# A change to a kernel

A Trainium2 kernel in Tile. Each change is traced through the code before it is run; then its result is given, and at the end why.

## The inputs

From the reference program:

~~~python
kernel_name = 'mk_seq_preln_d2_jaxref_r8_7c1e3d'
~~~

The reference program's inputs, by name, type and shape:

~~~text
L0_attn_x: float32 [8, 512, 256]
L0_attn_Wq: float32 [256, 256]
L0_attn_Wk: float32 [256, 64]
L0_attn_Wv: float32 [256, 64]
L0_attn_Wo: float32 [256, 256]
L0_ffn_router_w: float32 [32, 256]
L0_ffn_w_gate: float32 [32, 256, 96]
L0_ffn_w_up: float32 [32, 256, 96]
L0_ffn_w_down: float32 [32, 96, 256]
L1_attn_w_qkv: float32 [256, 768]
L1_attn_b_qkv: float32 [768]
L1_attn_w_out: float32 [256, 256]
L1_attn_b_out: float32 [256]
L1_ffn_gate_w: float32 [16, 256]
L1_ffn_w1: float32 [16, 176, 256]
L1_ffn_w2: float32 [16, 256, 176]
L1_ffn_w3: float32 [16, 176, 256]
L1_ffn_sw1: float32 [352, 256]
L1_ffn_sw2: float32 [256, 352]
L1_ffn_sw3: float32 [352, 256]
~~~

## The kernel

This version passes the check below. Parts that the changes do not touch are left out, as marked.

~~~python
from contextlib import ExitStack
import concourse.bass as bass
import concourse.tile as tile
from concourse import mybir
from concourse._compat import with_exitstack
F32 = mybir.dt.float32
BF16 = mybir.dt.bfloat16
I32 = mybir.dt.int32
U32 = mybir.dt.uint32
AF = mybir.ActivationFunctionType
ALU = mybir.AluOpType
AX = mybir.AxisListType
ENG = mybir.EngineType
P = 128
NB, T, D = 8, 512, 256
NT = T // P
ND = D // P
H, HKV, DH = 16, 4, 16
NG = 4
NCK = H // NG
# ... lines 21 to 27 left out
SPLIT = (4, 6)
# ... lines 29 to 60 left out
BANKS = [[0], [1, 3], [2]]
QOFF = {0: (0, 0), 1: (1, 0), 3: (1, 3 * P), 2: (2, 0)}
NGAP = NCK * len(BANKS)
LEAST = (0.0, 1.6, 1.2)
SUM_LO, SUM_HI = 1e-20, 1e30
def segments(n, inner, width):
    out, at, end = [], n * P, min((n + 1) * P, width)
    while at < end:
        e = at // inner
        stop = min(end, (e + 1) * inner)
        out.append((e, at - n * P, stop - n * P))
        at = stop
# ... lines 73 to 88 left out
):
    nc = tc.nc
    PSUM = bass.MemoryType.PSUM
    cpool = ctx.enter_context(tc.tile_pool(name="const", bufs=1, reuse_waits="tile"))
    xpool = ctx.enter_context(tc.tile_pool(name="x", bufs=1, reuse_waits="tile"))
    gpool = ctx.enter_context(tc.tile_pool(name="gate_up", bufs=1, reuse_waits="tile"))
    rpool = ctx.enter_context(tc.tile_pool(name="routes", bufs=NB, reuse_waits="tile"))
# ... lines 96 to 102 left out
    nc.gpsimd.affine_select(
        out=upper16, in_=ones16, pattern=[[1, P]], compare_op=ALU.is_gt, fill=0.0, base=0, channel_multiplier=-1
# ... lines 105 to 114 left out
    nc.gpsimd.affine_select(
        out=causal, in_=ones16, pattern=[[1, P]], compare_op=ALU.is_ge, fill=0.0, base=0, channel_multiplier=-1
# ... lines 117 to 126 left out
    x_after = [drp.tile([NB, P, NT * D], F32, tag=f"x_after{n}", name=f"x_after{n}") for n in range(2)]
# ... lines 128 to 168 left out
    bias1 = cpool.tile([P, BBW], F32, tag="bias1", name="bias1")
    nc.sync.dma_start(out=bias1, in_=b1)
    tpool = ctx.enter_context(tc.tile_pool(name="tiles", bufs=1, reuse_waits="tile"))
    class Layer:
        def __init__(self, n, part, seqs, n_e, k, gu):
            self.n, self.part, self.seqs, self.n_e, self.k, self.gu = n, part, seqs, n_e, k, gu
            self.name = f"{n}{part}"
            self.w_r = rw[:, : ND * E0] if n == 0 else rw[:, ND * E0 :]
            self.cap = len(seqs) * T + P
            self.most_tiles = len(seqs) * T * k // P + n_e
            self.n_tiles = len(seqs) * T * k // P + n_e // 2 + (6 if n_e > 16 else 4)
            name = self.name
            self.width = D + n_e
            self.xg = drp.tile([n_e * self.cap + P, self.width], F32, tag=f"xg{name}", name=f"xg{name}")
            self.yg = drp.tile([self.most_tiles * P, D], F32, tag=f"yg{name}", name=f"yg{name}")
            self.slab = cpool.tile([P, n_e], F32, tag=f"slab{name}", name=f"slab{name}")
            nc.gpsimd.iota(
                self.slab, [[self.cap, n_e]], base=1, channel_multiplier=0, allow_small_or_imprecise_dtypes=True
            )
            self.next = cpool.tile([P, n_e], F32, tag=f"next{name}", name=f"next{name}")
            nc.vector.tensor_copy(self.next, self.slab)
            self.shift = cpool.tile([P, n_e], F32, tag=f"shift{name}", name=f"shift{name}")
            def routes(what, width, dtype):
                return {
                    b: rpool.tile([P, NT, width], dtype, tag=f"{what}{n}", name=f"{what}{n}_{b}") for b in seqs
                }
            self.keys, self.chosen = routes("key", n_e, F32), routes("chosen", n_e, BF16)
        def tiles(self, again):
            return self.most_tiles if again else self.n_tiles
        def group(self, again):
            return f"{'again' if again else 'rows'}{self.name}"
    lays, fines = [], []
    for n, (n_e, k, gu) in enumerate(((E0, K0, GU0), (E1, K1, GU1))):
        parts = (range(SPLIT[n]), range(SPLIT[n], NB))
        lays.append([Layer(n, part, seqs, n_e, k, gu) for part, seqs in enumerate(parts)])
        fine = cpool.tile([P, NCK * NT * NG], F32, tag=f"fine{n}", name=f"fine{n}")
        nc.gpsimd.memset(fine, 1.0)
        fines.append(fine)
    most = max(lay.most_tiles for both in lays for lay in both)
    overs = cpool.tile([1, 4], F32, tag="overs", name="overs")
    numbers = tpool.tile([P, most + 1], F32, tag="numbers", name="numbers")
    nc.gpsimd.iota(numbers, [[1, most + 1]], base=0, channel_multiplier=0, allow_small_or_imprecise_dtypes=True)
    firsts = tpool.tile([1, most], F32, tag="firsts", name="firsts")
    nc.vector.tensor_scalar(firsts, numbers[:1, :most], float(P), None, ALU.mult)
    def lay_of(n, b):
        return lays[n][b >= SPLIT[n]]
    def inverse_root(var, lnp, name):
        v = lnp.tile([P, NT], F32, tag="v", name=f"v_{name}")
        nc.vector.tensor_scalar(v, var, LN_EPS, None, ALU.add)
        bits = lnp.tile([P, NT], I32, tag="bits", name=f"bits_{name}")
        nc.vector.tensor_scalar(bits, v.bitcast(I32), 1, None, ALU.arith_shift_right)
        r = lnp.tile([P, NT], F32, tag="rstd", name=f"rstd_{name}")
        nc.vector.tensor_scalar(r.bitcast(I32), bits, -1.0, float(0x5F3759DF), ALU.mult, ALU.add)
        w = lnp.tile([P, NT], F32, tag="w", name=f"w_{name}")
        for _ in range(3):
            nc.vector.scalar_tensor_tensor(w, r, -0.5, r, ALU.mult, ALU.mult)
            nc.vector.tensor_tensor(w, w, v, ALU.mult)
            nc.vector.scalar_tensor_tensor(r, w, 1.5, r, ALU.add, ALU.mult)
        return r
    def layernorm(x, lnp, name, tag="xn", bufs=1, spare=0, behind=None):
        stats = lnp.tile([P, NT, 6], F32, tag="stats", name=f"stats_{name}")
        mv = lnp.tile([P, NT, 2], F32, tag="mv", name=f"mv_{name}")
        for t in range(NT):
            with tc.issue_after(behind) if behind else ExitStack():
                nc.vector.bn_stats(out=stats[:, t, :], in_=x[:, t, :])
            nc.vector.bn_aggr(out=mv[:, t, :], in_=stats[:, t, :])
        rstd = inverse_root(mv[:, :, 1], lnp, name)
        xn = lnp.tile([P, NT, D + spare], F32, tag=tag, name=f"xn_{name}", bufs=bufs)
        for t in range(NT):
            nc.vector.tensor_scalar(
# ... lines 239 to 247 stand in the diff
            tr = bank(f"xT_{name}_{c}")
            for t in range(NT):
                nc.tensor.transpose(tr[:, t * P : (t + 1) * P], xn[:, t, c * P : (c + 1) * P], ident)
            nc.scalar.copy(xT[:, c, :], tr)
            yield 0.5
        yield -0.6
        return xT
    def ffn_parts(smp, bank):
        def route(n, b, xn, xT, name, again):
            lay = lay_of(n, b)
            n_e, k, group = lay.n_e, lay.k, lay.group(again)
            lg = bank(f"lg_{name}")[:, : NT * n_e].rearrange("p (t e) -> p t e", t=NT)
            for t in range(NT):
                for c in range(ND):
                    nc.tensor.matmul(
                        lg[:, t, :], xT[:, c, t * P : (t + 1) * P], lay.w_r[:, c * n_e : (c + 1) * n_e],
                        start=(c == 0), stop=(c == ND - 1),
                    )
            yield 1.9
            top = smp.tile([P, NT], F32, tag="top", name=f"top_{name}")
            nc.vector.tensor_reduce(top, lg, AX.X, ALU.max)
            spare = 0 if k == 8 else 8
            ev = smp.tile([P, NT, n_e + spare], F32, tag="ev", name=f"ev_{name}")
            if spare:
                nc.vector.memset(ev, -1.0)
            pe = ev[:, :, :n_e]
            nc.vector.tensor_tensor(pe, lg, top.unsqueeze(2).to_broadcast([P, NT, n_e]), ALU.subtract)
            nc.scalar.activation(pe, pe, AF.Exp)
            yield -0.4
            best = smp.tile([P, NT, 8], F32, tag="best", name=f"best_{name}")
            rest = smp.tile([P, NT, n_e + spare], F32, tag="rest", name=f"rest_{name}")
            for t in range(NT):
                nc.vector.max(out=best[:, t, :], in_=pe[:, t, :])
            if spare:
                nc.vector.memset(best[:, :, k:], -1.0)
            for t in range(NT):
                nc.vector.match_replace(
                    out=rest[:, t, :], in_to_replace=best[:, t, :], in_values=ev[:, t, :], imm_value=-2.0
                )
            yield -0.4
            chosen = lay.chosen[b]
            nc.vector.tensor_scalar(chosen, rest[:, :, :n_e], -1.5, None, ALU.is_lt)
            wt = xn[:, :, D : D + n_e]
            nc.vector.tensor_tensor(wt, pe, chosen, ALU.mult)
            den = smp.tile([P, NT], F32, tag="den", name=f"den_{name}")
            nc.vector.tensor_reduce(den, wt if k == K0 else pe, AX.X, ALU.add)
            nc.vector.reciprocal(den, den)
            nc.vector.tensor_tensor(wt, wt, den.unsqueeze(2).to_broadcast([P, NT, n_e]), ALU.mult)
            before = smp.tile([P, NT, n_e], BF16, tag="before", name=f"before_{name}")
            nc.vector.tensor_copy(before[:, 0, :], chosen[:, 0, :])
            for t in range(1, NT):
                nc.vector.tensor_tensor(before[:, t, :], before[:, t - 1, :], chosen[:, t, :], ALU.add)
            yield -0.4
            rk = bank(f"rk_{name}")[:, : (NT + 1) * n_e].rearrange("p (t e) -> p t e", e=n_e)
            for t in range(NT + 1):
                if t < NT:
                    nc.tensor.matmul(rk[:, t, :], upper16, chosen[:, t, :], start=True, stop=(t == 0))
                if t > 0:
                    nc.tensor.matmul(rk[:, t, :], ones16, before[:, t - 1, :], start=(t == NT), stop=True)
            key = lay.keys[b]
            nc.vector.tensor_tensor(
                key, rk[:, :NT, :], lay.next.unsqueeze(1).to_broadcast([P, NT, n_e]), ALU.add
            )
            nc.vector.tensor_tensor(lay.next, lay.next, rk[:, NT, :], ALU.add)
            nc.vector.tensor_tensor(key, key, chosen, ALU.mult)
            keys = smp.tile([P, NT, 8], F32, tag="keys", name=f"keys_{name}")
            for t in range(NT):
                nc.vector.max(out=keys[:, t, :], in_=key[:, t, :])
            rows = rpool.tile([P, NT, k], U32, tag=f"rows{n}", name=f"rows_{name}", bufs=4)
            nc.vector.tensor_scalar(rows, keys[:, :, :k], -1.0, 0.0, ALU.add, ALU.max)
# ... lines 318 to 326 left out
        def shared(w, xT, x, name):
            hs = smp.tile([P, NS, T], F32, tag="hs", name=f"hs_{name}", bufs=1)
            for n in range(NS):
                rows = min(P, IS1 - n * P)
                g, u = bank(f"sg_{name}_{n}"), bank(f"su_{name}_{n}")
                for o, base in ((g, 0), (u, ND * P)):
                    for c in range(ND):
                        at = base + c * P
                        nc.tensor.matmul(
                            o[:rows, :], w[:, n, at : at + rows], xT[:, c, :], start=(c == 0), stop=(c == ND - 1)
# ... lines 337 to 355 left out
    def general_parts(awp, lnp, atp, ptp, smp, bank, vbias1=None):
# ... lines 357 to 366 left out
        def project(w, lo, step, xn, name):
            o = bank(name)
            for c in range(ND):
                at = c * step + lo
                nc.tensor.matmul(o, w[:, at : at + P], xn[:, c, :], start=(c == 0), stop=(c == ND - 1))
            return o
        def project_v(w, lo, step, xn, name):
            o = bank(name).rearrange("p (t f) -> p t f", t=NT)
            for t in range(NT):
                for c in range(ND):
                    at = c * step + lo
                    nc.tensor.matmul(
                        o[:, t, :], xn[:, c, t * P : (t + 1) * P], w[:, at : at + P],
# ... lines 380 to 465 left out
        def attention0(b, w):
            x, name = xs[b], f"a0_{b}"
            xn = yield from turned(layernorm(x, lnp, name), lnp, bank, name)
# ... lines 469 to 488 left out
            for c in range(NCK):
# ... lines 490 to 496 left out
                yield from attend(qT, kT, v1, oT[:, c, :], f"{name}_{c}")
            project_out(w["o"], oT, x, name)
            yield
        def attention1(b, w):
            x, name = xs[b], f"a1_{b}"
            xn = yield from turned(layernorm(x, lnp, name), lnp, bank, name)
            bq, bk = (bias1[:, lo:hi] for lo, hi in (BB["q"], BB["k"]))
            oT = atp.tile([P, NCK, T], F32, tag="oT", name=f"oT_{name}", bufs=1)
            for c in range(NCK):
# ... lines 506 to 515 left out
                yield from attend(qT, kT, v1, oT[:, c, :], f"{name}_{c}", w["strict"])
# ... lines 517 to 519 left out
    class Attention:
        def __init__(self, n, late, ptp, ps, bank, wo, masked=None):
            self.n, self.fine, self.late, self.ptp, self.ps, self.bank, self.wo = n, fines[n], late, ptp, ps, bank, wo
            self.heads, self.otok, self.rec = {}, {}, {}
            self.last = None
            self.masked = masked
        def scores(self, b, c, n, probs):
            js, name = BANKS[n], f"a{self.n}_{b}_{c}_{n}"
# ... lines 528 to 530 left out
            for j in js:
                at = QOFF[j][1]
                for g in range(NG):
                    r = slice(32 * g, 32 * g + 32)
                    nc.tensor.matmul(
                        st[:, g, at : at + T - j * P], kT[r, j * P : (j + 1) * P], qT[r, j * P :],
# ... lines 537 to 541 left out
        def mask(self, n, probs):
            for j in BANKS[n]:
                d = probs[n][:, :, QOFF[j][1] : QOFF[j][1] + P]
                self.masked = nc.vector.tensor_tensor(
                    d, d, causal.unsqueeze(1).to_broadcast([P, NG, P]), ALU.mult
                ).ins
        def products(self, b, c, probs):
            late, name = self.late, f"a{self.n}_{b}_{c}"
            o = self.ps.tile([P, T], F32, tag="o", name=f"o_{name}", bufs=1)
            v1, v_at = self.heads[b](c)[2:]
            for step, j in enumerate((0, 1, 3, 2)):
                n, at = QOFF[j]
                for g in range(NG):
                    nc.tensor.matmul(
                        o[32 * g : 32 * g + 32, j * P :], v1[:, j, v_at + g * (DH + 1) :][:, :32],
                        probs[n][:, g, at : at + T - j * P], start=(step == 0), stop=(step == NT - 1),
                    )
            self.osb = late.tile([P, T], F32, tag="osb", name=f"osb_{name}", bufs=1)
            nc.scalar.copy(self.osb, o)
        def normalize(self, b, c, probs):
            late, name = self.late, f"a{self.n}_{b}_{c}"
            if c == 0:
                self.otok[b] = late.tile([P, NT, NCK, NG, DH], F32, tag="otok", name=f"otok_{name}", bufs=1)
                self.rec[b] = late.tile([P, NCK, NT, NG], F32, tag="rec", name=f"rec_{name}", bufs=2)
            ot = self.bank(f"ot_{name}")
            for t in range(NT):
                nc.tensor.transpose(ot[:, t * P : (t + 1) * P], self.osb[:, t * P : (t + 1) * P], ident)
            ot = ot.rearrange("p (t g d) -> p t g d", t=NT, g=NG)
            rec = self.rec[b][:, c, :, :]
            nc.vector.reciprocal(rec, ot[:, :, :, ONE])
            nc.vector.tensor_tensor(
                self.otok[b][:, :, c, :, :], ot[:, :, :, :DH],
                rec.unsqueeze(3).to_broadcast([P, NT, NG, DH]), ALU.mult,
            )
        def steps(self, b):
            for c in range(NCK):
                probs = {}
                for n in range(len(BANKS)):
                    self.scores(b, c, n, probs)
                    if self.last:
                        (self.products, self.normalize, lambda *_: None)[n](*self.last)
                    yield
                    self.mask(n, probs)
                self.last = (b, c, probs)
        def flush(self):
            self.products(*self.last)
            self.normalize(*self.last)
        def output(self, b, x):
            fine, name = self.fine, f"a{self.n}_{b}"
            recs = self.rec[b].rearrange("p c t g -> p (c t g)")
            nc.vector.scalar_tensor_tensor(fine, recs, 1.0 / SUM_HI, fine, ALU.is_ge, ALU.mult)
            nc.vector.scalar_tensor_tensor(fine, recs, 1.0 / SUM_LO, fine, ALU.is_le, ALU.mult)
            oT = self.late.tile([P, ND, T], F32, tag="oT", name=f"oT_{name}", bufs=1)
            flat = self.otok[b].rearrange("p t c g d -> p t (c g d)")
            for k in range(ND):
                tr = self.bank(f"oT_{name}_{k}")
                for t in range(NT):
                    nc.tensor.transpose(tr[:, t * P : (t + 1) * P], flat[:, t, k * P : (k + 1) * P], ident)
                nc.scalar.copy(oT[:, k, :], tr)
                yield 0.5
            yield -1.0
            for h in range(NT // 2):
                y = self.bank(f"y_{name}_{h}").rearrange("p (t d) -> p t d", t=2)
                for i in range(2):
                    t = 2 * h + i
                    for k in range(ND):
                        nc.tensor.matmul(
                            y[:, i, :], oT[:, k, t * P : (t + 1) * P], self.wo[:, k, :],
                            start=(k == 0), stop=(k == ND - 1),
                        )
                nc.vector.tensor_tensor(x[:, 2 * h : 2 * h + 2, :], x[:, 2 * h : 2 * h + 2, :], y, ALU.add)
                yield 1.75
    class Fill:
# ... lines 615 to 631 stand in the diff
            return max(cost, 0.0)
    def pipeline(att, before, after, t_before, t_after, share, ahead=None):
        def finish(b):
            yield from att.output(b, xs[b])
# ... lines 636 to 666 stand in the diff
        wo = pool.tile([P, ND, D], F32, tag="wo", name="wo")
        lo, _ = cols["o"]
        for c in range(NCK):
            load(
                wo[c % 2 * 64 : c % 2 * 64 + 64, c // 2, :],
                src[:, lo + c * D : lo + (c + 1) * D].rearrange("(g r) f -> g r f", g=NG)[:, :DH, :],
            )
        return wo
    def v_tiles(pool, n, heads, engine):
        tiles = []
        for i in range(n):
            v1 = pool.tile([P, NT, heads * (DH + 1) + 32 - DH - 1], F32, tag="v1", name=f"v1_{i}", bufs=n)
            engine.memset(v1, 1.0)
            tiles.append(v1)
        return tiles
    def v_heads(v1, t, heads):
        return v1[:, t, : heads * (DH + 1)].rearrange("p (h d) -> p h d", d=DH + 1)[:, :, :DH]
    def fast0(awp, lnp, atp, late, ptp, ps, bank):
        ahead = {0: read_x(0, lnp)}
        wq = awp.tile([P, ND, D + 2 * HKV * DH], F32, tag="wqkv", name="wqkv0")
        lo, hi = A0["q"]
        q_in = lnp.tile([P, hi - lo], F32, tag="xT", name="q_in")
        nc.scalar.dma_start(out=q_in, in_=a0[:, lo:hi])
        q_in = q_in.rearrange("p (k m s g r) -> p k m s g r", k=ND, m=2, s=2, g=NG)
        for k in range(ND):
            q_out = wq[:, k, :D].rearrange("p (m g s d) -> p m g s d", m=2, g=NG, s=2)
            for s in range(2):
                nc.vector.tensor_copy(q_out[:, :, :, s, :], q_in[:, k, :, s, :, :DH])
        for n, which in enumerate("kv"):
            lo, hi = A0[which]
            kv_in = awp.tile([P, ND, NG, 32], F32, tag="kv_in", name=f"{which}_in", bufs=1)
            nc.scalar.dma_start(out=kv_in.rearrange("p k g r -> p (k g r)"), in_=a0[:, lo:hi])
            at = D + n * HKV * DH
            nc.vector.tensor_copy(
                wq[:, :, at : at + HKV * DH].rearrange("p k (g d) -> p k g d", g=HKV), kv_in[:, :, :, :DH]
            )
        wo = load_out(late, a0, A0, nc.sync.dma_start)
        turn = []
        for which in ("cos", "sin"):
            lo, hi = A0[which]
            f = awp.tile([DH, T], F32, tag="turnf", name=f"{which}f", bufs=1)
            nc.scalar.dma_start(out=f, in_=a0[:DH, lo:hi])
            tr = bank(f"{which}t")[:, : NT * DH].rearrange("p (t d) -> p t d", t=NT)
            for t in range(NT):
                nc.tensor.transpose(tr[:, t, :], f[:, t * P : (t + 1) * P], ident[:DH, :DH])
            w = awp.tile([P, NT, DH], F32, tag=which, name=f"{which}0")
            nc.vector.tensor_copy(w, tr)
            turn.append(w)
        cos, sin = turn
        v1s = v_tiles(awp, 2, NG, nc.gpsimd)
        n_h = H + HKV
        hf = DH // 2
        att = Attention(0, late, ptp, ps, bank, wo)
        def before(b):
            name = f"a0_{b}"
            yield from load_x(b, lnp, bank, ahead.pop(b))
            if b + 1 < NB:
# ... lines 724 to 730 stand in the diff
            kr = atp.tile([P, NT, NG, 2, DH], F32, tag="kr", name=f"kr_{name}", bufs=1)
            for t in range(NT):
                tok = bank(f"qkv_{name}_{t}")
                for k in range(ND):
                    nc.tensor.matmul(
                        tok[:, : D + 2 * HKV * DH], xn[:, k, t * P : (t + 1) * P], wq[:, k, :],
                        start=(k == 0), stop=(k == ND - 1),
                    )
                qk = tok[:, : n_h * DH].rearrange("p (h d) -> p h d", d=DH)
                a = atp.tile([P, n_h, DH], F32, tag="rota", name=f"rota_{name}_{t}")
                r = atp.tile([P, n_h, DH], F32, tag="rotb", name=f"rotb_{name}_{t}")
                nc.vector.tensor_tensor(a, qk, cos[:, t, :].unsqueeze(1).to_broadcast([P, n_h, DH]), ALU.mult)
                nc.vector.tensor_tensor(
                    r[:, :, :hf], qk[:, :, hf:], sin[:, t, :hf].unsqueeze(1).to_broadcast([P, n_h, hf]), ALU.mult
                )
                nc.vector.tensor_tensor(
                    r[:, :, hf:], qk[:, :, :hf], sin[:, t, hf:].unsqueeze(1).to_broadcast([P, n_h, hf]), ALU.mult
                )
                nc.vector.tensor_tensor(
                    qr[:, t, :].rearrange("p (h d) -> p h d", d=DH), a[:, :H, :], r[:, :H, :], ALU.add
                )
                shape = [P, HKV, 2, DH]
                nc.vector.tensor_tensor(
                    kr[:, t, :, :, :], a[:, H:, :].unsqueeze(2).to_broadcast(shape),
                    r[:, H:, :].unsqueeze(2).to_broadcast(shape), ALU.add,
                )
                nc.vector.tensor_copy(
                    v_heads(v1, t, NG), tok[:, n_h * DH :][:, : HKV * DH].rearrange("p (g d) -> p g d", g=HKV)
                )
                yield 1.4
            qT = atp.tile([P, 2, T], F32, tag="qT", name=f"qT_{name}")
            for m in range(2):
                tr = bank(f"qT_{name}_{m}")
                for t in range(NT):
                    nc.tensor.transpose(tr[:, t * P : (t + 1) * P], qr[:, t, m * P : (m + 1) * P], ident)
                nc.scalar.copy(qT[:, m, :], tr)
                yield 0.5
            kT = atp.tile([P, 2, T], F32, tag="kT", name=f"kT_{name}")
            tr = bank(f"kT_{name}")
            for t in range(NT):
                nc.tensor.transpose(
                    tr[:, t * P : (t + 1) * P], kr[:, t, :, :, :].rearrange("p g s d -> p (g s d)"), ident
                )
            nc.scalar.activation(kT[:, 0, :], tr, AF.Copy, scale=half[:, 0:1])
            nc.vector.tensor_scalar(kT[:, 1, :], tr, half[:, 1:2], None, ALU.mult)
            att.heads[b] = lambda c: (qT[:, c // 2, :], kT[:, c % 2, :], v1, 0)
            yield 0.5
        return att, before
    def weights1(pool):
        w, loads = {}, []
        def load(out, in_):
            loads.append((out, in_))
        for which in "qk":
            w[which] = pool.tile([P, ND, 2, P], F32, tag=f"w{which}", name=f"w{which}1")
            lo, hi = A1[which]
            w_in = a1[:, lo:hi].rearrange("p (k m s g d) -> p k m s g d", k=ND, m=2, s=2, g=NG)
            w_out = w[which].rearrange("p k m (g s d) -> p k m g s d", g=NG, s=2)
            for k in range(ND):
                for m in range(2):
                    for s in range(2):
                        load(w_out[:, k, m, :, s, :], w_in[:, k, m, s, :, :DH])
        w["v"] = wv = pool.tile([P, ND, D], F32, tag="wv", name="wv1")
        lo, hi = A1["v"]
        for k in range(ND):
            load(
                wv[:, k, :].rearrange("p (h d) -> p h d", d=DH),
                a1[:, lo + k * NCK * P : lo + (k + 1) * NCK * P].rearrange("p (h r) -> p h r", h=H)[:, :, :DH],
            )
        w["o"] = load_out(pool, a1, A1, load)
        w["vb"] = vb = pool.tile([P, H, DH], F32, tag="vb", name="vb")
        load(vb, vb1.rearrange("o (h r) -> o h r", h=H)[:, :, :DH].to_broadcast([P, H, DH]))
# ... lines 802 to 806 left out
    def fast1(w, v1s, lnp, atp, late, ptp, ps, bank, last):
        wv, wo, vb, ob, qkb = (w[n] for n in ("v", "o", "vb", "ob", "qkb"))
        att = Attention(1, late, ptp, ps, bank, wo, last)
        def before(b):
            x, name = xs[b], f"a1_{b}"
            xn = layernorm(x, lnp, name, behind=att.masked)
            yield from free()
            xn = yield from turned(xn, lnp, bank, name)
# ... lines 815 to 832 left out
            for m in range(2):
# ... lines 834 to 836 left out
                qT.append(atp.tile([P, T], F32, tag="qT", name=f"qT_{name}_{m}", bufs=3))
# ... lines 838 to 842 left out
                kT.append(atp.tile([P, 2, T], F32, tag="kT", name=f"kT_{name}_{m}", bufs=3))
# ... lines 844 to 850 left out
            att.heads[b] = lambda c: (qT[c // 2], kT[c // 2][:, c % 2, :], v1, c * NG * (DH + 1))
        return att, before
    def tables(lay, small, bank, again, beside=None):
# ... lines 854 to 857 left out
        nc.vector.tensor_tensor(count, lay.next, lay.slab, ALU.subtract)
        ends = small.tile([1, n_e], I32, tag="ends", name=f"ends_{name}", bufs=1)
        nc.vector.tensor_scalar(ends, lay.next[:1, :], -1.0, None, ALU.add)
# ... lines 861 to 873 left out
        first = upto_first[:, P : P + n_e]
        nc.tensor.matmul(first, ntb[:n_e, :], upper[:n_e, :n_e], start=True, stop=True)
        yield 0.5
        nc.vector.tensor_copy(nt[:n_e, 2:3], upto_first[:n_e, 0:1])
        nc.vector.tensor_scalar(lay.shift, first, float(P), 1.0, ALU.mult, ALU.add)
# ... lines 879 to 900 left out
        for lo in range(0, n_e, 8):
            with tc.issue_after(beside.load) if beside else ExitStack():
# ... lines 903 to 906 left out
                at = [bass.ds(end, P) for end in v] + ([slice(n_e * lay.cap, None)] if lo == 0 else [])
                for rows in at:
# ... lines 909 to 912 left out
    class Beside:
        def __init__(self, *items):
# ... lines 915 to 918 left out
            self.last = None
        def add(self, first, last, steps, work):
            self.items.append([first, last, steps, iter(work), 0])
        def step(self, s):
            for item in self.items:
                first, last, steps, work, done = item
                while done < steps * (s + 1 - first) // (last - first):
                    next(work, None)
                    done += 1
                item[4] = done
        def finish(self):
            for item in self.items:
                drain(item[3])
    def experts(n, gu, dn, mp, ps, again, beside):
# ... lines 933 to 940 left out
        def registers(lay, i):
# ... lines 942 to 945 left out
            at = [
                nc.values_load_multi_w_load_instructions(
                    lay.offi[0:1, j, i : min(i + RB, lay.tiles(again))], engines=[eng], min_val=0, max_val=(lay.n_e - 1) * step,
                    skip_runtime_bounds_check_because="an expert's number is at most the last one's",
# ... lines 950 to 952 left out
            for j, (row, *off) in enumerate(zip(v, *at)):
# ... lines 954 to 973 left out
        def gate_up(lay, i):
# ... lines 975 to 977 left out
            if n == 0:
                whole = ps.tile([P, 2, 2 * inner], F32, tag="gu", name=f"gu_{name}_{part}_{i}")
                gus = [whole[:, 0, :], whole[:, 1, :]]
# ... lines 981 to 987 left out
            for j in range(2):
                at = offs[part, i + j][0]
                for c in range(ND):
                    nc.tensor.matmul(
                        gus[j], xT[:, j, c, :], gu[:, bass.ds(at + c * 2 * inner, 2 * inner)],
# ... lines 993 to 997 left out
            if n == 0:
                nc.scalar.activation(h, whole[:, :, :inner], AF.Silu)
# ... lines 1000 to 1002 left out
        def turn_h(lay, i):
# ... lines 1004 to 1010 left out
            beside.last = nc.vector.tensor_copy(hT[: chunks[0][1]], hp[: chunks[0][1]]).ins
            made["hT", part, i] = hT
        def down(lay, i):
# ... lines 1014 to 1016 left out
            for j in range(2):
                at = offs[part, i + j][1]
                for q, (lo, n_in) in enumerate(chunks):
                    nc.tensor.matmul(
                        y[:, j, :], hT[:n_in, q, j, :], dn[:n_in, bass.ds(at + q * D, D)],
# ... lines 1022 to 1027 left out
        with tc.manual_schedule(engines={ENG.PE}):
# ... lines 1029 to 1033 left out
            beside.finish()
# ... lines 1035 to 1063 left out
    def load_gate_up(w, src, inner, routed, part=0, parts=1):
        for n, lo, hi, e, at in list(pieces(inner, routed))[part::parts]:
            for g in range(2):
                out_ = w[:, e * 4 * inner : (e + 1) * 4 * inner].rearrange("p (c g i) -> p g c i", c=ND, g=2)
                in_ = src[n][:, : 2 * ND * P].rearrange("p (g c i) -> p g c i", c=ND, g=2)
                nc.sync.dma_start(out=out_[:, g, :, at : at + hi - lo], in_=in_[:, g, :, lo:hi])
    def load_down(w, src, inner, routed):
        chunks = -(-inner // P)
        width = inner // chunks
        for n, lo, hi, e, at in pieces(inner, routed):
            while lo < hi:
                q, r = at // width, at % width
# ... lines 1076 to 1078 left out
                lo, at = lo + rows, at + rows
# ... lines 1080 to 1094 left out
    def results(seqs, gat, op, ps, again="", behind=lambda: None):
# ... lines 1096 to 1103 left out
        yield from begin(seqs[0])
        for b, after in zip(seqs, [*seqs[1:], None]):
            if after is not None:
                yield from begin(after)
            for i, g in enumerate(made.pop(b)):
                for lo in range(0, NT, 2):
                    with tc.issue_after(behind()) if behind() else ExitStack():
# ... lines 1111 to 1123 left out
    def drain(part):
        for _ in part:
            pass
# ... lines 1127 to 1142 left out
        nc.vector.tensor_tensor(bad, out_of, over, ALU.add)
        return bad
    def pools(s, n, general):
        names = {"probs": 4, "att": 2, "attn_w": 1, "late": 1, "small": 2, "ln": 2}
        made = {k: s.enter_context(tc.tile_pool(name=f"{k}{n}{'g' * general}", bufs=v, reuse_waits="tile")) for k, v in names.items()}
        made["ps"] = s.enter_context(tc.tile_pool(name=f"ps_a{n}{'g' * general}", bufs=1, space=PSUM, reuse_waits="tile"))
        return [made[k] for k in ("attn_w", "ln", "att", "late", "probs", "small", "ps")]
    def all_experts(n, gw, gat, again=False, weights=()):
        g = "g" * again
        with ExitStack() as s:
            dwp = s.enter_context(tc.tile_pool(name=f"down{n}{g}", bufs=1, reuse_waits="tile"))
            mp = s.enter_context(tc.tile_pool(name=f"moe{n}{g}", bufs=3, reuse_waits="tile"))
            small = s.enter_context(tc.tile_pool(name=f"tables{n}{g}", bufs=1, reuse_waits="tile"))
            ps = s.enter_context(tc.tile_pool(name=f"ps_m{n}{g}", bufs=2, space=PSUM, reuse_waits="tile"))
            inner, chunks, src, routed = (I0, 1, f0, N0) if n == 0 else (I1, ND1, f1, N1R)
            dw = dwp.tile([P, lays[n][0].n_e * chunks * D], F32, tag="dw", name=f"dw{n}{g}")
            load_down(dw, src, inner, routed)
            def bank(name):
                return ps.tile([P, T], F32, tag="y", name=name)
            def x_in_ring():
                for b in range(SPLIT[0]):
                    fetch_x(b, x_after[0], f"a1{g}")
                yield
                for b in range(SPLIT[0]):
                    yield from gathers(0, b, gat, g)
            def x_kept():
                with tc.issue_after(beside.load):
                    keep_x(NB - 1, x_after[n])
                yield
            def weights_loaded():
                for o, i in weights:
                    with tc.issue_after(beside.load):
                        nc.sync.dma_start(out=o, in_=i)
                    yield
            first, second = (lay.tiles(again) // 2 for lay in lays[n])
            done = first + 8
            end = first + second + 6
            beside = Beside()
            beside.add(2, min(34, first - 4), 6 + lays[n][1].n_e // 8, tables(lays[n][1], small, bank, again, beside))
            if not again:
                beside.add(8, 9, 1, x_kept())
            beside.add(
                first // 2, end, len(weights), weights_loaded(),
            )
            if n == 0:
                beside.add(done, end, SPLIT[0] * 16 + 1, x_in_ring())
            else:
                beside.add(
                    done, end, SPLIT[1] * 8, results(range(SPLIT[1]), gat, gat, ps, g, lambda: beside.last)
                )
            experts(n, gw, dw, mp, ps, again, beside)
            return beside.last
    PARTS = 4
    with ExitStack() as s:
        awp, lnp, atp, late, ptp, smp, ps = pools(s, 0, False)
        bank = banks(ps, 3)
        att, before = fast0(awp, lnp, atp, late, ptp, ps, bank)
        route, _ = ffn_parts(smp, bank)
        gw0 = gpool.tile([P, E0 * GU0], F32, tag="gu", name="gw0")
        def after0(b):
            name = f"f0_{b}"
            kept = keep_x(b, x_after[0]) if b < NB - 1 else None
            xn = layernorm(xs[b], lnp, name, "xn_rows", 2, E0)
            yield from free()
            xT = yield from turned(xn, lnp, bank, name)
            yield from route(0, b, xn, xT, name, False)
            if b < PARTS:
                with tc.issue_after(kept):
                    load_gate_up(gw0, f0, I0, N0, b, PARTS)
            if b == 1:
                yield from biases1(smp, bank)
# ... lines 1214 to 1220 stand in the diff
        gat = s1.enter_context(tc.tile_pool(name="gather", bufs=1, reuse_waits="tile"))
        w1, loads1 = weights1(wp1)
        last = all_experts(0, gw0, gat, weights=loads1)
        with ExitStack() as s:
            awp, lnp, atp, late, ptp, smp, ps = pools(s, 1, False)
            v1s = v_tiles(awp, 2, H, nc.vector)
            bank = banks(ps, 3)
            att, before = fast1(w1, v1s, lnp, atp, late, ptp, ps, bank, last)
            route, shared = ffn_parts(smp, bank)
            gw1 = gpool.tile([P, E1 * GU1], F32, tag="gu", name="gw1")
            def ahead1(b):
                if b >= SPLIT[0]:
                    fetched = fetch_x(b, x_after[0], "a1")
                    with tc.issue_after(fetched):
                        load_gate_up(gw1, f1, I1, N1R, b - SPLIT[0], NB - SPLIT[0])
                    yield
                    yield from gathers(0, b, gat)
            def after1(b):
                name = f"f1_{b}"
                xn = layernorm(xs[b], lnp, name, "xn_rows", 1, E1)
                yield from free()
                xT = yield from turned(xn, lnp, bank, name)
                routed, beside = route(1, b, xn, xT, name, False), shared(w1["s"], xT, xs[b], name)
                for made in (routed, beside, routed, routed, beside, routed, routed):
                    yield next(made)
                drain(routed)
                yield from beside
                if b < NB - 1:
                    keep_x(b, x_after[1])
# ... lines 1250 to 1256 stand in the diff
        with ExitStack() as s:
            gat = s.enter_context(tc.tile_pool(name=f"gather1{again}", bufs=1, reuse_waits="tile"))
            all_experts(1, gw, gat, bool(again))
            ps = s.enter_context(tc.tile_pool(name=f"ps_out{again}", bufs=1, space=PSUM, reuse_waits="tile"))
            drain(results(range(SPLIT[1], NB), gat, gat, ps, again))
    last_part(gw1)
    bad = redo(out_of)
    def general0():
        with ExitStack() as s:
            awp, lnp, atp, late, ptp, smp, ps = pools(s, 0, True)
            bank = banks(ps, 8)
            w0 = load_attn(awp, a0, A0, A0W, 0)
            attention0, _ = general_parts(awp, lnp, atp, ptp, smp, bank)
            route, _ = ffn_parts(smp, bank)
            for lay in lays[0]:
                nc.vector.tensor_copy(lay.next, lay.slab)
            def all_of(b, name):
                yield from load_x(b, lnp, bank)
                yield from attention0(b, w0)
                keep_x(b, x_after[0])
                xn = layernorm(xs[b], lnp, name, "xn_rows", 1, E0)
                xT = yield from turned(xn, lnp, bank, name)
                yield from route(0, b, xn, xT, name, True)
            for b in range(NB):
                drain(all_of(b, f"f0g_{b}"))
            drain(tables(lays[0][0], smp, bank, True))
    def general1(gat):
        with ExitStack() as s:
            awp, lnp, atp, late, ptp, smp, ps = pools(s, 1, True)
            bank = banks(ps, 8)
            w = load_attn(awp, a1, A1, A1W, 1)
            vbias1 = awp.tile([P, NCK * P], F32, tag="vbias1", name="vbias1")
            nc.sync.dma_start(out=vbias1, in_=vb1.to_broadcast([P, NCK * P]))
            for m in range(ND):
                lo, _ = BB["o"]
                nc.sync.dma_start(
                    out=w["o"][ONE : ONE + 1, m * P : (m + 1) * P],
                    in_=b1[:, lo + m : lo + m + 1].rearrange("p o -> o p"),
                )
            sw1 = awp.tile([P, NS, 2 * ND * P + D], F32, tag="sw1", name="sw1g")
            for n in range(NS):
                nc.sync.dma_start(out=sw1[:, n, :], in_=f1[N1R // P + n])
            _, attention1 = general_parts(awp, lnp, atp, ptp, smp, bank, vbias1)
            route, shared = ffn_parts(smp, bank)
            for lay in lays[1]:
                nc.vector.tensor_copy(lay.next, lay.slab)
            def all_of(b, name):
                if b >= SPLIT[0]:
                    fetch_x(b, x_after[0], "a1g")
                    drain(gathers(0, b, gat, "g"))
                yield from attention1(b, w)
                xn = layernorm(xs[b], lnp, name, "xn_rows", 1, E1)
                xT = yield from turned(xn, lnp, bank, name)
                yield from route(1, b, xn, xT, name, True)
                yield from shared(sw1, xT, xs[b], name)
                keep_x(b, x_after[1])
            for b in range(NB):
                drain(all_of(b, f"f1g_{b}"))
            drain(tables(lays[1][0], smp, bank, True))
    v = nc.values_load(
        bad[0:1, 0:1], min_val=0, max_val=P + 4,
        skip_runtime_bounds_check_because="it counts partitions that are not fine, and parts that needed more tiles",
    )
    with tc.If(v != 0):
        with ExitStack() as s:
            gat = s.enter_context(tc.tile_pool(name="gatherg", bufs=1, reuse_waits="tile"))
            general0()
            gw = gpool.tile([P, E0 * GU0], F32, tag="gu", name="gw0g")
            load_gate_up(gw, f0, I0, N0)
            all_experts(0, gw, gat, True)
            general1(gat)
# ... lines 1328 to 1385 left out
def kernel(**inputs):
    import numpy as np
    import concourse.bacc as _bacc
    from concourse.bass_utils import run_bass_kernel_spmd as _run
# ... lines 1390 to 1436 left out
    x = i["L0_attn_x"].reshape(NB, T, ND, P).transpose(0, 3, 2, 1)
# ... lines 1438 to 1451 left out
    args = [
        nc.dram_tensor(k, v.shape, mybir.dt.from_np(v.dtype), kind="ExternalInput").ap()
        for k, v in arrays.items()
    ]
    args.append(nc.dram_tensor("out_0_dram", (NB, P, ND, T), F32, kind="ExternalOutput").ap())
# ... lines 1457 to 1460 left out
    return np.ascontiguousarray(y.transpose(0, 3, 2, 1).reshape(NB, T, D))
~~~

## The check

Each version is built for the chip and then run in the instruction-level simulator with its race detector on. The run must end, and the outputs must be finite and agree with the reference within bounds. A version can fail by a data race, a semaphore race, a deadlock, NaN or inf, wrong values, a read of memory that it has not written, or a refusal by the build. The simulator fills memory that was never written with NaN and refuses most reads of bytes that still belong to an earlier tile. Tile gives a tile its slot at its first write; tiles of one tag take their slots in the order in which the code first writes them, while other ready work may be reordered; a deadlock over slots is found when the kernel is built.

## Change 1, to the kernel above

~~~diff
--- before.py
+++ after.py
@@ -239,9 +239,9 @@
                 xn[:, t, :D], x[:, t, :], mv[:, t, 0:1], rstd[:, t : t + 1], ALU.subtract, ALU.mult
             )
         return xn
-    def free(pause=0.55):
+    def free():
         for _ in range(4):
-            yield -pause
+            yield -0.75
     def turned(xn, lnp, bank, name):
         xT = lnp.tile([P, ND, T], F32, tag="xT", name=f"xT_{name}")
         for c in range(ND):
@@ -615,17 +615,22 @@
         def __init__(self, part, total, share, first, last):
             self.part, self.total, self.first, self.last = part, total, first, last
             whole = sum(share[k % len(BANKS)] for k in range(first, last + 1))
-            self.share = [s / whole for s in share]
+            self.share = [total * s / whole for s in share]
+            self.gap = -1
             self.at = self.due = 0.0
             self.waits = False
-        def gap(self, k):
-            self.due += self.total * self.share[k % len(BANKS)] * (self.first <= k <= self.last)
+        def pass_gap(self, n):
+            self.gap += 1
+            if self.gap >= self.first:
+                self.due += self.share[n]
         def behind(self):
-            return (self.due - self.at) / self.total if self.part else -1.0
+            return (self.due - self.at) / self.total
+        def able(self):
+            return self.part and self.gap >= self.first and (self.behind() > 0.0 or not self.waits)
         def make(self):
             cost = next(self.part, None)
             if cost is None:
-                self.part = None
+                self.part = ()
                 return 0.0
             self.waits = cost < 0.0
             self.at += abs(cost)
@@ -636,31 +641,35 @@
             yield from after(b)
         with tc.manual_schedule(engines={ENG.PE}):
             drain(before(0))
+            fills = []
             for b in range(NB):
-                fills = []
                 if b:
-                    fills.append(Fill(finish(b - 1), t_after(b - 1), share, 2, NGAP - 1))
+                    last = NGAP + 1 if b + 1 < NB else NGAP - 1
+                    fills.append(Fill(finish(b - 1), t_after(b - 1), share, 2, last))
                 if b + 1 < NB:
                     fills.append(Fill(before(b + 1), t_before, share, 0, NGAP - 2))
                 early = ahead(b + 3) if ahead and b + 3 < NB else iter(())
                 for k, _ in enumerate(att.steps(b)):
                     filled = 0.0
                     for fill in fills:
-                        fill.gap(k)
+                        fill.pass_gap(k % len(BANKS))
                     while True:
-                        able = [f for f in fills if f.part and k >= f.first and (f.behind() > 0.0 or not f.waits)]
+                        able = [f for f in fills if f.able()]
                         if not able:
                             break
                         fill = max(able, key=lambda f: f.behind())
                         if fill.behind() <= 0.0 and filled >= LEAST[k % len(BANKS)]:
                             break
                         filled += fill.make()
-                    next(early, None)
-                    next(early, None)
-                for fill in fills:
-                    if fill.part:
+                    for fill in [f for f in fills if f.gap > f.last]:
                         drain(fill.part)
+                        fills.remove(fill)
+                    if k > 1:
+                        next(early, None)
+                        next(early, None)
                 drain(early)
+            for fill in fills:
+                drain(fill.part)
             att.flush()
             drain(finish(NB - 1))
     def load_out(pool, src, cols, load):
@@ -724,7 +733,7 @@
                 ahead[b + 1] = read_x(b + 1, lnp)
             x = xs[b]
             xn = layernorm(x, lnp, name)
-            yield from free(0.75)
+            yield from free()
             xn = yield from turned(xn, lnp, bank, name)
             v1 = v1s[b % 2]
             qr = atp.tile([P, NT, D], F32, tag="qr", name=f"qr_{name}", bufs=1)
@@ -1214,7 +1223,7 @@
             if b == SPLIT[0] - 1:
                 yield from tables(lays[0][0], smp, bank, False)
         pipeline(
-            att, before, after0, 12.7, lambda b: 12.7 + (b == 1) + 5.0 * (b == SPLIT[0] - 1), (0.05, 0.55, 0.4)
+            att, before, after0, 12.7, lambda b: 13.5 + (b == 1) + 5.0 * (b == SPLIT[0] - 1), (0.05, 0.55, 0.4)
         )
     with ExitStack() as s1:
         wp1 = s1.enter_context(tc.tile_pool(name="attn_w1", bufs=1, reuse_waits="tile"))
@@ -1250,7 +1259,7 @@
                 if b == SPLIT[1] - 1:
                     yield from tables(lays[1][0], smp, bank, False)
             pipeline(
-                att, before, after1, 14.3, lambda b: 28.4 + 4.0 * (b == SPLIT[1] - 1), (0.25, 0.42, 0.33), ahead1
+                att, before, after1, 15.1, lambda b: 29.2 + 4.0 * (b == SPLIT[1] - 1), (0.25, 0.42, 0.33), ahead1
             )
             out_of = not_fine(bank)
     def last_part(gw, again=""):
~~~

### Trace

1. The hunks in order.
 - `free()`: four yields of -0.75 in place of -`pause`; generator timing only.
 - `Fill`: shares pre-multiplied by total, its own gap counter `self.gap`, `pass_gap(n)`, `able()`, and `()` as the finished mark.
 - `pipeline`: `fills` now outlives one sequence; `finish(b - 1)` may run to its gap `NGAP + 1`; each fill is drained when `f.gap > f.last`; `early` advances only for k > 1. This moves the program order of PE work and so touches PSUM banks, the tags xT, xn_rows, oT, otok, and the x tiles.
 - `before` of layer 0: `free()` without an argument, same value.
 - Both `pipeline` calls: totals 13.5, 15.1 and 29.2.

2. Names. Is an old caller left? `fill.gap(k)` has become `fill.pass_gap(k % len(BANKS))`, and the integer `self.gap` replaces the method. `free(0.75)` was the only printed call with an argument; the rest are `free()`. `able()` with `part == ()` returns `()`, which is false, so `next(())` is never called. `drain(())` loops zero times. No Python error appears in the printed code.

3. Run `before(b + 1)`, first 0, last 10 (NGAP is 4 * 3 = 12). Its gap is 0 at k=0 and 11 at k=11; `11 > 10` drains it at the end of k=11. Scores of b+1 come at k=0 of the next trip, after `att.heads[b + 1]` is set. The first trip is covered by `drain(before(0))`. No KeyError and no read of an unwritten qT or kT.

4. Run `finish(b - 1)`, added at trip b with gap equal to k, first 2, last 13. Gap 12 is k=0 and 13 is k=1 of trip b+1; gap 14 at k=2 drains it. For b=7, last is 11, gap ends at 11, and `for fill in fills: drain(fill.part)` ends it before `att.flush()`. finish(5) is drained at k=2 of trip 7. finish(7) runs after flush. All eight sequences are finished, each once. `for fill in [f for ...]` is a copy, so `fills.remove(fill)` skips nothing.

5. Shares. For last=13, `whole` covers k=2..13, four of each index: 4.0 for both layers. For layer 0 the dues are 1.35 at gap 2, 0.17 at gap 3, 1.86 at gap 4. Layer 1 gets 29.2 * 0.33 / 4 = 2.41 at gap 2. Past `last`, `due` still grows, so the fill is behind and able until it is exhausted or drained.

6. otok has bufs=1. Can `normalize(b, 0)` write otok[b] before `output(b - 1)` has read otok[b-1] in PE order? normalize of (b, 0) is called at k=4. The fill starts at k=2 with due 1.35. output yields 0.5, 0.5, -1.0: at 0 and at 0.5 it is behind, so both groups of transposes from `flat` are issued in k=2. In layer 1 they are too, with 2.41. The loop stops only when the largest `behind()` is not positive, so another fill cannot starve it. `normalize(b - 1, 3)`, at k=1, comes before. rec has bufs=2 and its last reads are at the start of output. No cycle.

7. late's oT, bufs=1: output(b) starts at k=2 of trip b+1, while finish(b-1) is far past its own `wo` matmuls, about 5.5 cost units into its total. One output is live at a time.

8. Three streams at k=2: finish(b-1), before(b+2), finish(b). Could after(b) start before after(b-1) has ended? In k=2, layer 1, finish(b) goes 0.5, 1.0, 2.0, then 3.75 against due 2.41, which ends with the first h half. In layer 0 it stops at 2.0 against 1.35. layernorm of after(b) lies past the second h half, and the drain of after(b-1) closes k=2. The after streams stay in order, so xn_rows (bufs=1 in layer 1), smp's tags and the `lay.next` chain keep their order.

9. lnp's xT, bufs=2. before's xT comes after load and/or four waits of 0.75, some 3 units of 15.1, around gap 2 or 3. after's xT comes after 5.5 + 3 of 29.2, near gap 5. The sequence is therefore before(b+1), after(b-1), before(b+2), after(b). Could before(b+2) need the slot that `shared` of after(b-1) still reads? before(b+1) has ended by k=11 of trip b, so its slot is the free one, also by rotation. after(b) comes after the drain. Two slots suffice.

10. v1s has two tiles. before(b+2) writes `v1s[b % 2]` in trip b+1; the last reader, `products(b, 3)`, is called in steps at k=0 before the yield, hence before any fill. The first-gap value 0 did not change, so the order holds.

11. x tiles. At trip b, `ahead(b + 3)` fetches x[b+3] while after(b-1) is using x[b-1]. The passing code could hold b-1..b+3, five. Now after(b-2) lasts into k=2 of trip b; would a fetch at k=0 make six? `if k > 1:` puts the fetch after the drain in k=2, so the count stays five: finish(0) is drained at k=2 of trip 2, then x[5] is fetched. In layer 0, before(b+2) at k=0 adds x[b+2] to at most b-1, b, b+1: at most four. The definition of xs is left out; five in layer 1 is no more than the passing code could hold.

12. `early` now has 20 `next` calls in place of 24. ahead1 yields once, then gathers, which `SPLIT[0] * 16 + 1` counts as 16 each. Seventeen fit, and `drain(early)` ends it regardless, before before(b+3) is started in trip b+2.

13. PSUM: `banks(ps, 3)`. The new overlap puts route or shared of after(b-1) beside before(b+2) in k=0..2. Can a bank be waited for by PE while its release needs a later PE instruction? lg is fully written before `yield 1.9` and read by `tensor_reduce` and `tensor_tensor` on VectorE, which depend on nothing later on PE. tok, tr, rk, ot and y are written and read between yields. VectorE is not under `manual_schedule(engines={ENG.PE})`. The tail of `shared` and the middle of fast1's `before` are left out; their banks were already interleaved with another stream. Bank collisions between two engines, which the Trainium skill says under its PSUM page raise an error and are not arbitrated, are kept apart by Tile's own semaphores on tiles; no raw semaphore is touched.

14. Long tails: tables(lays[0][0]) in after0(3) can now run into k=0..2 of trip 5. It reads `lay.next` of part 0; after0(4) uses lays[0][1], and starts later in any case. Values do not depend on the interleaving.

15. No fault found. The riskiest new order is that of the fetch of x[b+3] and after(b-2); `if k > 1:` puts the fetch behind the drain. Next in risk is a bank held across a yield in unprinted lines, a possible build deadlock. The forecast is a pass.

Verdict before the run: it passes the check (chance of passing: 83 in 100).

### Result

The version passed the check. It also gave the right result on a Trainium2 chip.

## Why change 1 passed

A near version produced NaN or inf:

~~~text
NonfiniteError: x_after1_94 has 131072 nan elements, 100%
~~~

From that version to this one:

~~~diff
--- before.py
+++ after.py
@@ -669,4 +669,6 @@
                         next(early, None)
                 drain(early)
+            for fill in fills:
+                drain(fill.part)
             att.flush()
             drain(finish(NB - 1))
~~~

The riskiest place is the end of the last trip, because `fills` now outlives each sequence. Inside the loop a fill is drained only on `f.gap > f.last`. At b = 7, `finish(6)` gets `last = NGAP - 1` = 11. `pass_gap` runs 12 times, so `gap` ends at 11, and 11 > 11 is false: no trip drains it. Only `for fill in fills: drain(fill.part)` after the loop does, before `att.flush()`. This rule comes from the code.

The near version lacks those two lines. The `while True` loop stops calling `make` once the fill is no longer behind and either waits or `filled` has reached `LEAST`, so a tail of `finish(6)` can stay unissued. In `after1` the tail ends with `keep_x(b, x_after[1])`, the only printed call that stores sequence 6's part of `x_after1`, apart from the one in `general1`, which runs only under `tc.If(v != 0)`. The message reports 131072 NaN elements, 100%. That equals P * NT * D = 128 * 4 * 256, one of the NB = 8 blocks, never written and so still NaN. It does not name the sequence; 6 is likely. In `after0` the `keep_x` comes first, which fits `x_after0` not being the one reported.

Earlier fills need no such line: with `last` 13 they reach gap 14 at k = 2 of the next trip, and `before` fills reach 11 > 10.

The trace in hindsight. Step 4 decided it: it saw that for b = 7 "last is 11, gap ends at 11" and that the drain before `att.flush()` ends the fill, which is exactly what the near version lacked. Recounted: dues 1.35, 0.17, 1.86 and 2.41, output cost 5.5, and 20 against 24 `next` calls all hold. Step 15 ranked the fetch of x[b+3] and a bank held across a yield as riskiest; the pass settles both for the check, and the right result was also seen on a chip. Step 11 rested on the left-out definition of `xs`, step 12 on the left-out body of `gathers`, and step 13 on the left-out parts of `shared` and `fast1`.

To carry over. When a change lets generators of work outlive the loop trip that made them, work out for the last trip whether the drain condition can still become true, and find the line after the loop that runs the remainder, above all where its last statement is a store.
